# A change to a kernel

A Trainium2 kernel in raw Bass. Each change is traced through the code before it is run; then its result is given, and at the end why.

## The kernel

This version passes the check below. Parts that the changes do not touch are left out, as marked.

~~~python
import math
from contextlib import ExitStack
import concourse.bass as bass
from concourse import mybir
P = 128
GROUP = 4
RING = 8
X_RING = 4
EARLY = 4
C_RING = 4
FIRST, LAST = -10, 4
ROUNDING = 9
class Batch:
    def __init__(self, k):
        self.k = k
    def __add__(self, d):
        return Batch(self.k + d)
    def __sub__(self, d):
        return Batch(self.k - d)
    def exists(self, batches):
        return 0 <= self.k < batches
    def follows(self, batches):
        return self.k >= batches
    def count(self, each, done, unit=1):
        return each * (self.k // unit) + done
class Step:
    def __init__(self, sem, unit=1):
        self.sem, self.unit = sem, unit
    def of(self, batch):
        return self.sem, batch.count(1, 1, self.unit)
def build_kernel(nc, x, ctx, keys, gate_w, gate_b, out_w, ffn_w, s_in, s_k, bias,
                 c_ident, c_gsel, c_hsel, out):
    f32, bf16, fp8, i32 = mybir.dt.float32, mybir.dt.bfloat16, mybir.dt.float8e4, mybir.dt.int32
    ALU, ACT = mybir.AluOpType, mybir.ActivationFunctionType
    B, S, E = x.shape
    NH = gate_w.shape[3] // 2
    DH = E // NH
    T = S // P
    C = E // P
    F = ffn_w.shape[1]
    R = GROUP * NH
    U = 2
    W = DH + 1
    Q = P // 2
    HEAD = 3 * Q
    EPS, LN_EPS = 1e-6, 1e-5
    Q_SCALE = DH ** -0.5
    TOP = 1e17
    N_SCALE = math.sqrt(LN_EPS * DH)
    WIDE_PIECES = C * S // P
    assert (T, C, U, DH) == (2, 4, 2, 64)
    es = ExitStack()
    with es:
        def sb(name, shape, dt=f32):
            return es.enter_context(nc.sbuf_tensor(name, shape, dt))
        def sem(name):
            return es.enter_context(nc.semaphore(name))
        def step(name):
            return Step(sem(name))
        def scan_step(name):
            return Step(sem(name), GROUP)
# ... lines 62 to 78 left out
        ncs = sb("ncs", [R, S])
        ex = sb("ex", [R, 2 * S])
        top_neg = sb("top_neg", [R, 1])
        am = sb("am", [P, 2, 2 * S])
        facs = sb("facs", [P, 2, GROUP, 4, NH])
        k_w = sb("k_w", [P, E])
        dec = sb("dec", [P, 2, 4, U * HEAD])
# ... lines 86 to 103 left out
        ident = sb("ident", [P, P])
        ident_bf = sb("ident_bf", [P, P], bf16)
        gsel = sb("gsel", [P, GROUP, 2 * R])
        hsel_f = sb("hsel_f", [P, R])
        hsel = sb("hsel", [P, R], bf16)
        hsel_neg = sb("hsel_neg", [P, R], bf16)
        later = sb("later", [P, P], bf16)
        w_gates = sb("w_gates", [P, 3, C, 2 * NH])
        w_x = sb("w_x", [P, C, 32])
        w_c = sb("w_c", [P, C, 32])
        b_if = sb("b_if", [P, 1])
# ... lines 115 to 131 left out
        def banks(name, n):
            return es.enter_context(nc.psum_tensor(name, [P, n, 512], f32))
# ... lines 134 to 147 left out
        scan_consts_in, weights_in = sem("scan_consts_in"), sem("weights_in")
        pool_set, dve_set = sem("pool_set"), sem("dve_set")
# ... lines 150 to 157 left out
        z_abs_set, z_exp_set, z_log_set = scan_step("z_abs_set"), scan_step("z_exp_set"), scan_step("z_log_set")
        z_relu_set, ncs_set, a_set, max_set = (scan_step(n) for n in ("z_relu_set", "ncs_set", "a_set", "max_set"))
        exponents = scan_step("exponents")
        rest_set = [scan_step(f"rest_set{i}") for i in range(2)]
        exps_set, facs_turned, facs_kept = scan_step("exps_set"), scan_step("facs_turned"), scan_step("facs_kept")
        keys_weighed, state_summed, state_kept = step("keys_weighed"), step("state_summed"), step("state_kept")
        args = [step(f"args{q}") for q in range(4)]
# ... lines 165 to 183 left out
        block = es.enter_context(nc.Block())
        def slots(slot, *mode):
            for index in range(FIRST, B + LAST):
                slot(Batch(index), *mode)
# ... lines 188 to 192 left out
        def live(b):
            return b.exists(B)
        def scans(b):
            return b.k % GROUP == 0 and b.exists(B)
        def gate_rows(f, t):
            return slice((2 * t + f) * R, (2 * t + f + 1) * R)
        def heads(ap):
            return ap.rearrange("p (h d) -> p h d", d=DH)
        def by_head(ps):
            return ps[:, :, 0:4 * W].rearrange("p u (h w) -> p u h w", w=W)
        def tile_heads(b, t):
            return g_sb[:, b.k % 2, t, :, :].rearrange("p c (u w) -> p u c w", u=U)
        def head_sums(b):
            return g_sb[:, b.k % 2, :, :, 0:U * W:U * W - 1].rearrange("p t c u -> p (t c) u")
        def factors(b, k):
            return facs[:, b.k // GROUP % 2, b.k % GROUP, k, :]
        def values(b, t):
            return c_sb[:, b.k % C_RING, t, :, 1:1 + U * DH]
        N_FFN_W_SET = ROUNDING * C
        N_POOL_SET, N_FIRST_SET, N_SCAN_SET, N_DVE_SET = 8, 11, 14, 25
        N_WIDE = ROUNDING * WIDE_PIECES
        @block.sync
        def _(sp):
            def rows_of(t, b):
                return t[bass.ds(b.k, 1), :, :].rearrange("o (t p) e -> p (o t) e", p=P)
            def begin_x(b):
                r = b.k % X_RING
                if b.follows(X_RING):
                    sp.wait_ge(*q_normed.of(b - X_RING))
                sp.dma_start(x_sb[:, r, :, :], rows_of(x, b)).then_inc(x_in[r], 16)
            def load_x(b):
# ... lines 224 to 229 left out
            def context(b):
                return ctx[bass.ds(b.k, 1), :, :, :, :].rearrange("o p t c e -> p (o t) c e")
            def load_c(b):
                r = b.k % C_RING
                if b.follows(C_RING):
                    sp.wait_ge(*keys_weighed.of(b - C_RING))
                    sp.wait_ge(*summed[1].of(b - C_RING))
                sp.dma_start(c_sb[:, r, :, :, :], context(b)).then_inc(c_in[r], 16)
            def begin_keys(b):
                r = b.k % RING
                if b.follows(RING):
                    sp.wait_ge(*scored[1].of(b - RING))
                sp.dma_start(kT[:, r, :, :], keys[bass.ds(b.k, 1), :, :, :].rearrange("o p c s -> p (o c) s")).then_inc(keys_in[r], 16)
# ... lines 243 to 245 left out
            def load_first(b):
                r = b.k % 2
                if b.follows(2):
                    sp.wait_ge(*summed[1].of(b - 2))
                for t in range(T):
                    rows = slice(t * Q, (t + 1) * Q)
                    sp.dma_start(c_first[rows, r, t, :, :], context(b)[rows, t, :, :]).then_inc(first_in[r], 16)
            def store(b):
                sp.wait_ge(*out_set[1].of(b))
                sp.dma_start(rows_of(out, b), o_sb[:, b.k % 2, :, :]).then_inc(stored, 16)
            sp.dma_start(w_gates[:, :, :, :], gate_w).then_inc(gate_w_in, 16)
            sp.dma_start(ident[:, :], c_ident).then_inc(gate_w_in, 16)
            for col, s in ((0, s_in), (1, s_k)):
                sp.dma_start(sc[:, col:col + 1], s.partition_broadcast(P)).then_inc(scales_in, 16)
            for index in range(EARLY):
                begin_x(Batch(index))
                begin_keys(Batch(index))
                if index == 0:
                    for t, src in ((b_if, gate_b), (hsel_f, c_hsel)):
                        sp.dma_start(t[:, :], src).then_inc(scan_consts_in, 16)
                    sp.dma_start(gsel[:, :, :], c_gsel).then_inc(scan_consts_in, 16)
            sp.dma_start(w_ffn[:, :, :], ffn_w.rearrange("(c p) f -> p c f", p=P)).then_inc(weights_in, 16)
            sp.dma_start(b_ffn[:, :], bias.partition_broadcast(P)).then_inc(weights_in, 16)
            sp.dma_start(w_out[:, :], out_w.partition_broadcast(P)).then_inc(weights_in, 16)
            sp.wait_ge(pool_set, N_POOL_SET)
            def slot(m):
                if live(m + 10):
                    load_x(m + 10)
                if live(m - 2):
                    load_own(m - 2)
                if live(m + 7):
                    load_keys(m + 7)
                if live(m + 1):
                    load_first(m + 1)
                if live(m + 3):
                    load_c(m + 3)
                if live(m - 3):
                    store(m - 3)
            slots(slot)
            sp.wait_ge(stored, 16 * B)
        @block.tensor
        def _(pe):
# ... lines 288 to 304 left out
            def gates(b):
# ... lines 306 to 309 left out
                for w, src, first in ((w_x, qT, True), (w_c, kT, False)):
                    for c in range(C):
                        last = mm(part_ps[32 * c:32 * c + 32, :], w[:, c, :], src[:, r, c, :],
                                  start=first, stop=not first)
                last.then_inc(gates_summed.sem, 1)
            def scan_rows(b):
                pe.wait_ge(*gates_kept.of(b + (GROUP - 1)))
                if not b.follows(GROUP):
                    pe.wait_ge(scan_consts_in, 48)
                if b.follows(GROUP):
                    pe.wait_ge(*facs_kept.of(b - GROUP))
                for j in range(GROUP):
                    for t in range(T):
                        for f in range(2):
                            last = mm(rows_ps[(2 * t + f) * R:(2 * t + f + 1) * R, :], gsel[:, j, f * R:(f + 1) * R],
                                      g_part[:, j, t * P:(t + 1) * P], start=j == 0, stop=j == GROUP - 1)
                last.then_inc(rows_summed.sem, 1)
            def scan_turn(b):
                pe.wait_ge(*exps_set.of(b))
                pe.sem_inc(pe_passed, 1)
                for i in range(4):
                    last = turn(facs_ps[:, i * R:(i + 1) * R], ex[:, i * P:(i + 1) * P], ident[0:R, 0:R])
                last.then_inc(facs_turned.sem, 1)
            def arg(b, q):
                j, g = b.k % GROUP, b.k // GROUP % 2
                row = j * NH + 2 * U * (q // U) + q % U
                tops = am[:, g, :].bitcast(bf16).rearrange("p (s two) -> p s two", two=2)[:, :, 1]
                mine = hsel[:, row:row + U + 1:U]
                out = arg_ps[:, 0:U * HEAD].rearrange("p (h s n) -> p h s n", h=2, s=3)
                low, high = out[0:Q], out[Q:P]
                if q == 0:
                    pe.wait_ge(*rest_set[1].of(b))
                    if not b.follows(1):
                        pe.wait_ge(dve_set, N_SCAN_SET)
                    if b.follows(1):
                        pe.wait_ge(*decays[3].of(b - 1))
                else:
                    pe.wait_ge(*decays[q - 1].of(b))
                two = mine.unsqueeze(2).unsqueeze(3).broadcast_to([P, 2, 2, Q])
                one = mine.unsqueeze(2).broadcast_to([P, 2, Q])
                mm(low[:, :, 0:2, :], tops[:, 0:Q], two, start=True, stop=False)
                mm(high[:, :, 0::2, :], tops[:, 2 * Q:3 * Q], two, start=True, stop=False)
                mm(low[:, :, 2, :], tops[:, 3 * Q:4 * Q], one, start=False, stop=False)
                mm(high[:, :, 1, :], tops[:, Q:2 * Q], one, start=False, stop=False)
                for h in range(2):
                    neg = hsel_neg[:, row + U * h:row + U * h + 1].broadcast_to([P, Q])
                    mm(low[:, h, 0:2, :], neg, tops[:, S:S + 2 * Q], start=False, stop=False)
                    mm(high[:, h, 0::2, :], neg, tops[:, S + 2 * Q:S + 4 * Q], start=False, stop=False)
                    mm(low[:, h, 2, :], neg, tops[:, S + 3 * Q:S + 4 * Q], start=False, stop=False)
                    mm(high[:, h, 1, :], neg, tops[:, S + Q:S + 2 * Q], start=False, stop=False)
                mm(low[:, :, 0::2, :], ident_bf[:, 0:Q], later[:, 0:Q].unsqueeze(1).unsqueeze(2).broadcast_to([P, 2, 2, Q]),
                   start=False, stop=True)
                mm(high[:, :, 0:2, :], ident_bf[:, Q:P], later[:, Q:P].unsqueeze(1).unsqueeze(2).broadcast_to([P, 2, 2, Q]),
                   start=False, stop=True).then_inc(args[q].sem, 1)
            def scores(b, p):
                r = b.k % RING
                if p:
                    pe.wait_ge(*weighted[0].of(b))
                elif b.follows(1):
                    pe.wait_ge(*weighted[1].of(b - 1))
                pe.sem_inc(pe_passed, 1)
                for i in range(2):
                    c = 2 * p + i
                    out = qk_ps[:, :, i * HEAD:(i + 1) * HEAD].rearrange("p u (s n) -> p u s n", s=3)
                    for lower, key, query, n, to in ((True, 0, 0, 2, slice(0, 2)), (False, 2, 2, 2, slice(0, 3, 2)),
                                                     (True, 3, 3, 1, slice(2, 3)), (False, 1, 1, 1, slice(1, 2))):
                        for u in range(U):
                            half = slice(DH * u, DH * u + DH)
                            last = mm(out[0:Q, u, to, :] if lower else out[Q:P, u, to, :],
                                      kT[half, r, c, key * Q:(key + 1) * Q],
                                      qT[half, r, c, query * Q:(query + n) * Q], start=True, stop=True)
                last.then_inc(scored[p].sem, 1)
# ... lines 382 to 446 left out
            def slot(m, wide_z):
                if live(m + 3):
                    arg(m + 3, 0)
                if scans(m + 3):
                    scan_turn(m + 3)
                if live(m + 9):
                    turn_round(m + 9, 1)
                if live(m - 1):
                    ffn(m - 1, 1, wide_z)
                if live(m + 2):
                    within(m + 2, 0)
                if live(m + 3):
                    arg(m + 3, 1)
                    scores(m + 3, 0)
                if live(m + 2):
                    across(m + 2)
                if live(m + 9):
                    gates(m + 9)
                if live(m + 3):
                    arg(m + 3, 2)
                if live(m + 2):
                    within(m + 2, 1)
                if live(m):
                    ffn_turn(m)
                if live(m + 3):
                    arg(m + 3, 3)
                    scores(m + 3, 1)
                if scans(m + 6):
                    scan_rows(m + 6)
                if live(m + 10):
                    turn_round(m + 10, 0)
                if live(m):
                    ffn(m, 0, wide_z)
                if live(m + 3):
                    states(m + 3)
            slots_by_range(pe, slot)
        @block.scalar
        def _(act):
# ... lines 485 to 508 left out
            def keep_heads(b):
                act.wait_ge(*summed[0].of(b))
                if b.follows(2):
                    act.wait_ge(*h_centred[0].of(b - 2))
                af(tile_heads(b, 0), by_head(work_ps), ACT.Copy)
                af(floors_ps.rearrange("p (t h) -> p t h", t=T), facs[:, b.k // GROUP % 2, b.k % GROUP, 0:T, :],
                   ACT.Copy).then_inc(heads_kept[0].sem, 1)
# ... lines 516 to 535 left out
            def scan_abs(b):
                act.wait_ge(*rows_summed.of(b))
                if not b.follows(GROUP):
                    act.wait_ge(dve_set, N_SCAN_SET)
                if b.follows(GROUP):
                    act.wait_ge(*ncs_set.of(b - GROUP))
                for t in range(T):
                    rows = gate_rows(1, t)
                    done = af(z_abs[:, t * P:(t + 1) * P], rows_ps[rows, :], ACT.Abs, bias=b_if[rows, :])
                done.then_inc(z_abs_set.sem, 1)
            def scan_relu(b):
                act.wait_ge(*rows_summed.of(b))
                if not b.follows(GROUP):
                    act.wait_ge(dve_set, N_SCAN_SET)
                if b.follows(GROUP):
                    act.wait_ge(*ncs_set.of(b - GROUP))
                for t in range(T):
                    rows = gate_rows(1, t)
                    done = af(z_relu[:, t * P:(t + 1) * P], rows_ps[rows, :], ACT.Relu, bias=b_neg[rows, :], scale=-1.0)
                done.then_inc(z_relu_set.sem, 1)
            def scan_exp(b):
                act.wait_ge(*z_abs_set.of(b))
                af(z_abs[:, :], z_abs[:, :], ACT.Exp, scale=-1.0).then_inc(z_exp_set.sem, 1)
            def scan_log(b):
                act.wait_ge(*z_exp_set.of(b))
                af(z_abs[:, :], z_abs[:, :], ACT.Ln, bias=1.0).then_inc(z_log_set.sem, 1)
            def scan_exps(b):
                g = b.k // GROUP % 2
                a, mx = am[0:R, g, 0:S], am[0:R, g, S:2 * S]
                act.wait_ge(*exponents.of(b))
                af(ex[:, 0:S], ex[:, 0:S], ACT.Exp)
                af(ex[:, S:S + P], mx[:, P:S], ACT.Exp, scale=-1.0, bias=mx[:, P - 1:P])
                af(ex[:, S + P:2 * S], a[:, 0:P], ACT.Exp, bias=top_neg[:, :]).then_inc(exps_set.sem, 1)
            def keep_facs(b):
                act.wait_ge(*facs_turned.of(b))
# ... lines 571 to 615 left out
            def slot(m):
# ... lines 617 to 620 left out
                if scans(m + 4):
                    scan_abs(m + 4)
                    scan_relu(m + 4)
                if scans(m + 2):
                    scan_exps(m + 2)
                if live(m):
                    normaliser_square(m)
                if live(m + 8):
                    keep_turned(m + 8, 0)
# ... lines 630 to 663 left out
                    x_rstds(m + 10)
                if live(m + 2):
                    decay(m + 2, 2)
                if live(m + 8):
                    keep_gates(m + 8)
            slots(slot)
        @block.vector
        def _(dve):
# ... lines 672 to 674 left out
            def setup(ins):
                done[0] += 1
                ins.then_inc(dve_set, 1)
                dve.wait_ge(dve_set, done[0])
# ... lines 679 to 692 left out
            assert done[0] == N_FIRST_SET
            def scan_constants():
                done[0] = N_FIRST_SET
                dve.wait_ge(scan_consts_in, 48)
                setup(ve.tensor_copy(hsel[:, :], hsel_f[:, :]))
                setup(ts(b_neg[:, :], b_if[:, :], -1.0, None, ALU.mult))
                setup(ts(hsel_neg[:, :], hsel_f[:, :], -1.0, None, ALU.mult))
                assert done[0] == N_SCAN_SET
            def ffn_bias():
                done[0] = N_SCAN_SET
                dve.wait_ge(weights_in, 48)
                for part in range(3):
                    setup(ve.memset(b_rows[32 * part:32 * part + 1, :], 1.0))
                setup(ve.reciprocal(s_rec[:, :], s_out[:, :]))
                setup(ts(f_val, b_ffn[:, :], s_rec[:, :], None, ALU.mult))
                setup(ve.tensor_copy(b_high, f_val))
                setup(tt(f_mag, f_val, b_high, ALU.subtract))
                setup(ve.tensor_copy(b_mid, f_mag))
                setup(ve.tensor_copy(b_parts[0:32, :], b_high[0:32, :]))
                setup(ve.tensor_copy(b_parts[32:64, :], b_mid[32:64, :]))
                setup(tt(b_parts[64:96, :], f_mag[64:96, :], b_mid[64:96, :], ALU.subtract))
                assert done[0] == N_DVE_SET
# ... lines 715 to 724 left out
            def ffn_weights(c):
                steps = [0]
                def step(ins):
                    steps[0] += 1
                    ins.then_inc(ffn_w_set, 1)
                    dve.wait_ge(ffn_w_set, c * ROUNDING + steps[0])
                round_e4m3fn(w_ffn[:, c, :], w_ffn[:, c, :], s_inv[:, 1:2], f_val, f_mag, f_tmp, step)
# ... lines 732 to 747 left out
            def norm_scale(b):
                dve.wait_ge(*x_rstd.of(b))
                if b.follows(2):
                    dve.wait_ge(*q_normed.of(b - 2))
                for t in range(T):
                    done = ts(nb1[:, b.k % 2, t:t + 1], mv1[:, b.k % 2, t, 0:1], r1[:, b.k % 2, t:t + 1], -1.0, ALU.mult, ALU.mult)
                done.then_inc(x_shift.sem, 1)
            def matrix(b, p):
                mine = dec[:, b.k % 2, U * p:U * p + U, :]
                dve.wait_ge(*scored[p].of(b))
                dve.wait_ge(*decays[U * p + 1].of(b))
                tt(mine, qk_ps[:, :, 0:U * HEAD], mine, ALU.mult).then_inc(weighted[p].sem, 1)
            def carried(b):
                dve.wait_ge(*crossed.of(b))
                if b.follows(1):
                    dve.wait_ge(*heads_kept[1].of(b - 1))
                fac = factors(b, 2).rearrange("p (h u) -> p u h", u=U)
                tt(carry[:, :, :, :], by_head(work_ps), fac.unsqueeze(3).broadcast_to([P, U, NH // U, W]),
                   ALU.mult).then_inc(carried_over.sem, 1)
            def keep_heads(b):
                dve.wait_ge(*summed[1].of(b))
                if b.follows(2):
                    dve.wait_ge(*h_centred[1].of(b - 2))
                tt(tile_heads(b, 1), by_head(work_ps), carry[:, :, :, :], ALU.add).then_inc(heads_kept[1].sem, 1)
            def normaliser(b):
                dve.wait_ge(*heads_kept[0].of(b))
                dve.wait_ge(*heads_kept[1].of(b))
                stt(h_n0.rearrange("p (c u) -> p c u", u=U), head_sums(b), -1.0, floors_ps.rearrange("p (c u) -> p c u", u=U),
                    ALU.mult, ALU.max).then_inc(n_floored.sem, 1)
# ... lines 777 to 782 left out
            def head_stats(b, t):
                dve.wait_ge(*heads_kept[t].of(b))
                if b.follows(1):
                    dve.wait_ge(*h_centred[t].of(b - 1))
                    dve.wait_ge(*h_var.of(b - 1))
                for c in range(C):
                    first = t * NH + U * c
                    done = ve.bn_stats(bn_h[:, first:first + U, :].rearrange("p u k -> p (u k)"),
                                       g_sb[:, b.k % 2, t, c, 1:1 + U * DH].rearrange("p (u d) -> p d u", u=U))
                done.then_inc(h_stats[t].sem, 1)
            def head_centre(b, t):
                dve.wait_ge(*h_stats[t].of(b))
                if t == 0 and b.follows(2):
                    dve.wait_ge(*out_set[1].of(b - 2))
                mean = bn_h[:, t * NH:(t + 1) * NH, 1].rearrange("p (c u) -> p c u", u=U)
                tt(x1[:, b.k % 2, t, :].rearrange("p (c u d) -> p c u d", c=C, u=U),
                   g_sb[:, b.k % 2, t, :, 1:1 + U * DH].rearrange("p c (u d) -> p c u d", u=U),
                   mean.unsqueeze(3).broadcast_to([P, C, U, DH]), ALU.subtract).then_inc(h_centred[t].sem, 1)
# ... lines 801 to 814 left out
            def mix_scale(b):
                dve.wait_ge(*m_rstd.of(b))
                if b.follows(1):
                    dve.wait_ge(*z_set.of(b - 1))
                for t in range(T):
                    done = ts(nb2[:, t:t + 1], mv2[:, t, 0:1], r2[:, t:t + 1], -1.0, ALU.mult, ALU.mult)
                done.then_inc(m_shift.sem, 1)
# ... lines 822 to 825 left out
                def step(ins):
                    steps[0] += 1
                    ins.then_inc(wide_steps, 1)
                    if steps[0] < N_WIDE:
                        dve.wait_ge(wide_steps, b.count(N_WIDE, steps[0]))
# ... lines 831 to 847 left out
            def scan_a(b):
                g = b.k // GROUP % 2
                dve.wait_ge(*ncs_set.of(b))
                if b.follows(2 * GROUP):
                    dve.wait_ge(*args[3].of(b - (GROUP + 1)))
                for t in range(T):
                    cols = slice(t * P, (t + 1) * P)
                    done = stt(am[0:R, g, cols], rows_ps[gate_rows(0, t), :], b_if[0:R, :], ncs[:, cols], ALU.add, ALU.add)
                done.then_inc(a_set.sem, 1)
            def scan_max(b):
                g = b.k // GROUP % 2
                a, mx = am[0:R, g, 0:S], am[0:R, g, S:2 * S]
                dve.wait_ge(*a_set.of(b))
                ve.tensor_tensor_scan(mx, a, a, -3.0e38, ALU.max, ALU.max).then_inc(max_set.sem, 1)
            def scan_exponents(b):
                g = b.k // GROUP % 2
                mx = am[0:R, g, S:2 * S]
                dve.wait_ge(*max_set.of(b))
                if b.follows(GROUP):
                    dve.wait_ge(*facs_turned.of(b - GROUP))
                top = am[0:R, g, S + P - 1:S + P]
                ts(top_neg[:, :], top, -1.0, None, ALU.mult)
                tt(ex[:, 0:S], ncs[:, :], mx, ALU.subtract).then_inc(exponents.sem, 1)
            def scan_rest(b, n):
                g = b.k // GROUP % 2
                dve.wait_ge(*(rest_set[0] if n else max_set).of(b))
                if b.follows(2 * GROUP):
                    dve.wait_ge(*args[3].of(b - (GROUP + 1)))
                rows = am[n * R:(n + 1) * R, g, :]
                top = rows.bitcast(bf16).rearrange("p (s two) -> p s two", two=2)[:, :, 1]
                tt(am[(n + 1) * R:(n + 2) * R, g, :], rows, top, ALU.subtract).then_inc(rest_set[n].sem, 1)
            def slot(m, wide_z):
                if m.k == FIRST + 1:
                    scan_constants()
                if m.k == FIRST + 4:
                    ffn_bias()
                if m.k in range(FIRST + 4, FIRST + 4 + C):
                    ffn_weights(m.k - (FIRST + 4))
                if live(m - 1):
                    matrix(m - 1, 1)
                if live(m + 9):
# ... lines 889 to 892 left out
                    finish(m - 4, 1)
                if live(m - 3):
                    mix_stats(m - 3, 1)
                if scans(m + 1):
                    scan_max(m + 1)
                if scans(m + 2):
                    scan_sums(m + 2)
                if live(m - 3):
# ... lines 901 to 908 left out
                    mix_scale(m - 3)
                if live(m - 1):
                    carried(m - 1)
                if scans(m + 1):
                    scan_rest(m + 1, 0)
                if live(m - 2):
                    head_centre(m - 2, 1)
                if live(m):
                    matrix(m, 0)
                if live(m - 1):
                    keep_heads(m - 1)
                    head_stats(m - 1, 0)
                    normaliser(m - 1)
                if scans(m + 1):
                    scan_rest(m + 1, 1)
                if live(m + 8):
                    norm_scale(m + 8)
                if live(m - 1):
# ... lines 927 to 930 left out
                    head_stats(m - 1, 1)
                if scans(m + 2):
                    scan_a(m + 2)
                if live(m - 3) and wide_z:
                    quantise_wide(m - 3)
                if live(m - 3):
                    finish(m - 3, 0)
            slots_by_range(dve, slot)
        @block.gpsimd
        def _(pool):
            pl = nc.gpsimd
            pl.memset(c_first[:, :, :, :, :], 0.0).then_inc(pool_set, 1)
            pl.memset(b_parts[:, :], 0.0).then_inc(pool_set, 1)
            pl.memset(b_rows[:, :], 0.0).then_inc(pool_set, 1)
            pl.memset(w_x[:, :, :], 0.0).then_inc(pool_set, 1)
            pl.memset(am[:, :, :], 0.0).then_inc(pool_set, 1)
            pl.memset(w_c[:, :, :], 0.0).then_inc(pool_set, 1)
            pl.memset(later[:, :], -1e30).then_inc(pool_set, 1)
            pool.wait_ge(pool_set, 7)
            pl.affine_select(out=later[:, :], in_=later[:, :], compare_op=ALU.is_ge, fill=0.0, base=-1,
                             pattern=[[-1, P]], channel_multiplier=1).then_inc(pool_set, 1)
            pool.wait_ge(weights_in, 48)
            def weigh_keys(b):
                pool.wait_ge(*facs_kept.of(b))
                pool.wait_ge(c_in[b.k % C_RING], b.count(16, 16, C_RING))
                if b.follows(1):
                    pool.wait_ge(*state_summed.of(b - 1))
                pl.tensor_tensor(k_w[:, :].rearrange("p (c u d) -> p c u d", c=C, u=U),
                                 values(b, 0).rearrange("p c (u d) -> p c u d", u=U),
                                 factors(b, 3).rearrange("p (c u) -> p c u", u=U).unsqueeze(3).broadcast_to([P, C, U, DH]),
                                 ALU.mult).then_inc(keys_weighed.sem, 1)
            def head_norm(b, t):
                pool.wait_ge(*h_rstd.of(b))
                pool.wait_ge(*h_centred[t].of(b))
                h = heads(x1[:, b.k % 2, t, :])
                pl.tensor_tensor(h, h, h_r[:, t * NH:(t + 1) * NH].unsqueeze(2).broadcast_to([P, NH, DH]), ALU.mult).then_inc(h_normed[t].sem, 1)
            def head_var(b):
                pool.wait_ge(*h_stats[0].of(b))
                pool.wait_ge(*h_stats[1].of(b))
                pool.wait_ge(*n_squared.of(b))
                if b.follows(1):
                    pool.wait_ge(*h_logged.of(b - 1))
                pl.tensor_tensor(h_v[:, :], h_n2[:, :], bn_h[:, :, 2], ALU.add).then_inc(h_var.sem, 1)
            def scale_heads(b, t):
                pool.wait_ge(*h_normed[t].of(b))
                h = x1[:, b.k % 2, t, :]
                pl.tensor_tensor(h, h, w_out[:, :], ALU.mult).then_inc(h_scaled[t].sem, 1)
            def residual(b, t):
                pool.wait_ge(*h_scaled[t].of(b))
                pool.wait_ge(own_in[b.k % 2], b.count(16, 16, 2))
                pl.tensor_tensor(x1[:, b.k % 2, t, :], x1[:, b.k % 2, t, :], o_sb[:, b.k % 2, t, :],
                                 ALU.add).then_inc(x1_set[t].sem, 1)
            def slot(m):
                if live(m + 7):
                    residual(m + 7, 1)
                if live(m + 10):
                    weigh_keys(m + 10)
                if live(m + 8):
                    head_norm(m + 8, 0)
                    scale_heads(m + 8, 0)
                    head_norm(m + 8, 1)
                    scale_heads(m + 8, 1)
                if live(m + 9):
                    head_var(m + 9)
                if live(m + 8):
                    residual(m + 8, 0)
            slots(slot)
def shape_constants(n_heads):
    import numpy as np
    rows = GROUP * n_heads
    ident = np.eye(P, dtype=np.float32)
    gsel = np.zeros((P, GROUP, 2 * rows), np.float32)
    for chunk in range(P // 32):
        for j in range(GROUP):
            for h in range(n_heads):
                gsel[32 * chunk + h, j, j * n_heads + h] = 1
                gsel[32 * chunk + n_heads + h, j, rows + j * n_heads + h] = 1
    hsel = np.zeros((P, rows), np.float32)
    for part in range(3):
        for row in range(rows):
            hsel[part * rows + row, row] = 1
    return {"c_ident": ident, "c_gsel": gsel, "c_hsel": hsel}
def laid_out(ctx):
    import numpy as np
    B, S, E = ctx.shape
    T, C = S // P, E // P
    halves = ctx.reshape(B, T, 2, P // 2, E)
    rows = np.stack([halves[:, 0], halves[:, 1, ::-1]], axis=3)
    ones = np.ones((B, P, T, C, 1), ctx.dtype)
    rows = np.concatenate([ones, rows.reshape(B, P, T, C, P), ones], axis=4)
    columns = ctx.reshape(B, S, C, P).transpose(0, 3, 2, 1)
    return np.ascontiguousarray(rows), np.ascontiguousarray(columns)
def gate_tables(igate_w, igate_b, fgate_w, fgate_b):
    import numpy as np
    both = np.concatenate([igate_w, fgate_w])
    w = both.reshape(both.shape[0], 3, -1, P).transpose(3, 1, 2, 0)
    rows = np.concatenate([np.tile(igate_b, GROUP), np.tile(fgate_b, GROUP)])
    return np.ascontiguousarray(w), np.ascontiguousarray(np.tile(rows, P // rows.size).reshape(P, 1))
GATES = ["igate_w", "igate_b", "fgate_w", "fgate_b"]
INPUTS = ["L0_xattn_out_w", "L0_ffn_kernel", "L0_ffn_input_scale", "L0_ffn_kernel_scale", "L0_ffn_bias"]
def kernel(**inputs):
# ... lines 1032 to 1035 left out
    given = {"x": np.ascontiguousarray(inputs["x"])}
    given["ctx"], given["keys"] = laid_out(inputs["ctx_1024"])
    given["gate_w"], given["gate_b"] = gate_tables(*(inputs[f"L0_xattn_{gate}"] for gate in GATES))
    given.update({name: np.ascontiguousarray(inputs[name]) for name in INPUTS})
    given.update(shape_constants(given["gate_w"].shape[3] // 2))
    arrays, args = {}, []
    for name, a in given.items():
        arrays[f"in_{name}"] = a
        args.append(nc.dram_tensor(f"in_{name}", a.shape, mybir.dt.from_np(a.dtype), kind="ExternalInput").ap())
    args.append(nc.dram_tensor("out_0", given["x"].shape, mybir.dt.float32, kind="ExternalOutput").ap())
# ... lines 1046 to 1049 left out
~~~

## The check

Each version is built for the chip and then run in the instruction-level simulator with its race detector on. The run must end, and the outputs must be finite and agree with the reference within bounds. A version can fail by a data race, a semaphore race, a deadlock, NaN or inf, wrong values, a read of memory that it has not written, or a refusal by the build. The simulator fills memory that was never written with NaN and refuses most reads of bytes that still belong to an earlier tile.

## Change 1, to the kernel above

~~~diff
--- before.py
+++ after.py
@@ -9,6 +9,8 @@
 EARLY = 4
 C_RING = 4
 FIRST, LAST = -10, 4
+CONSTANTS_AT, WEIGHTS_AT = -9, -6
+PART_RING = 2
 ROUNDING = 9
 class Batch:
     def __init__(self, k):
@@ -29,7 +31,7 @@
     def of(self, batch):
         return self.sem, batch.count(1, 1, self.unit)
 def build_kernel(nc, x, ctx, keys, gate_w, gate_b, out_w, ffn_w, s_in, s_k, bias,
-                 c_ident, c_gsel, c_hsel, out):
+                 c_ident, c_gsel, c_keys, c_queries, out):
     f32, bf16, fp8, i32 = mybir.dt.float32, mybir.dt.bfloat16, mybir.dt.float8e4, mybir.dt.int32
     ALU, ACT = mybir.AluOpType, mybir.ActivationFunctionType
     B, S, E = x.shape
@@ -43,6 +45,13 @@
     W = DH + 1
     Q = P // 2
     HEAD = 3 * Q
+    SPAN = 6 * Q
+    PARTS = 3 * NH
+    KEY_ROWS = slice(Q, Q + PARTS)
+    QUERY_ROWS = slice(Q + PARTS, Q + 2 * PARTS)
+    ROWS = Q + 2 * PARTS
+    OWN = 3 * NH * SPAN + SPAN
+    IMAGE = NH * OWN
     EPS, LN_EPS = 1e-6, 1e-5
     Q_SCALE = DH ** -0.5
     TOP = 1e17
@@ -79,7 +88,13 @@
         ncs = sb("ncs", [R, S])
         ex = sb("ex", [R, 2 * S])
         top_neg = sb("top_neg", [R, 1])
-        am = sb("am", [P, 2, 2 * S])
+        am = sb("am", [R, 2, 2 * S])
+        rest = sb("rest", [R, 2 * S])
+        parts = sb("parts", [R, 3, 2 * S], bf16)
+        arg_keys = sb("arg_keys", [ROWS, PART_RING, S], bf16)
+        arg_queries = sb("arg_queries", [ROWS, PART_RING, NH, SPAN], bf16)
+        key_parts = nc.dram_tensor("key_parts", (2, GROUP, NH, 3, S), bf16).ap()
+        query_parts = nc.dram_tensor("query_parts", (2, GROUP, IMAGE), bf16).ap()
         facs = sb("facs", [P, 2, GROUP, 4, NH])
         k_w = sb("k_w", [P, E])
         dec = sb("dec", [P, 2, 4, U * HEAD])
@@ -104,10 +119,6 @@
         ident = sb("ident", [P, P])
         ident_bf = sb("ident_bf", [P, P], bf16)
         gsel = sb("gsel", [P, GROUP, 2 * R])
-        hsel_f = sb("hsel_f", [P, R])
-        hsel = sb("hsel", [P, R], bf16)
-        hsel_neg = sb("hsel_neg", [P, R], bf16)
-        later = sb("later", [P, P], bf16)
         w_gates = sb("w_gates", [P, 3, C, 2 * NH])
         w_x = sb("w_x", [P, C, 32])
         w_c = sb("w_c", [P, C, 32])
@@ -158,7 +169,9 @@
         z_abs_set, z_exp_set, z_log_set = scan_step("z_abs_set"), scan_step("z_exp_set"), scan_step("z_log_set")
         z_relu_set, ncs_set, a_set, max_set = (scan_step(n) for n in ("z_relu_set", "ncs_set", "a_set", "max_set"))
         exponents = scan_step("exponents")
-        rest_set = [scan_step(f"rest_set{i}") for i in range(2)]
+        high_set, rest_set, middle_set, parts_set = (scan_step(n) for n in ("high_set", "rest_set", "middle_set", "parts_set"))
+        blank_in, parts_stored = sem("blank_in"), sem("parts_stored")
+        parts_in = [sem(f"parts_in{r}") for r in range(PART_RING)]
         exps_set, facs_turned, facs_kept = scan_step("exps_set"), scan_step("facs_turned"), scan_step("facs_kept")
         keys_weighed, state_summed, state_kept = step("keys_weighed"), step("state_summed"), step("state_kept")
         args = [step(f"args{q}") for q in range(4)]
@@ -206,11 +219,17 @@
             return g_sb[:, b.k % 2, :, :, 0:U * W:U * W - 1].rearrange("p t c u -> p (t c) u")
         def factors(b, k):
             return facs[:, b.k // GROUP % 2, b.k % GROUP, k, :]
+        def image(g, j):
+            return query_parts[g, j, 0:PARTS * NH * SPAN].rearrange("(p n) -> p n", p=PARTS)
+        def own_columns(g, at, n):
+            own = query_parts[g, :, :].rearrange("j (h o) -> (j h) o", h=NH)[:, 0:3 * NH * SPAN]
+            return own.rearrange("r (n c) -> r n c", n=3)[:, :, at:at + n]
         def values(b, t):
             return c_sb[:, b.k % C_RING, t, :, 1:1 + U * DH]
         N_FFN_W_SET = ROUNDING * C
-        N_POOL_SET, N_FIRST_SET, N_SCAN_SET, N_DVE_SET = 8, 11, 14, 25
+        N_POOL_SET, N_FIRST_SET, N_SCAN_SET, N_DVE_SET = 5, 11, 12, 23
         N_WIDE = ROUNDING * WIDE_PIECES
+        N_PARTS, N_BLANK = 16 * 4, 16 * (2 * PART_RING + 2)
         @block.sync
         def _(sp):
             def rows_of(t, b):
@@ -250,6 +269,24 @@
                 for t in range(T):
                     rows = slice(t * Q, (t + 1) * Q)
                     sp.dma_start(c_first[rows, r, t, :, :], context(b)[rows, t, :, :]).then_inc(first_in[r], 16)
+            def store_parts(b):
+                g = b.k // GROUP % 2
+                sp.wait_ge(*parts_set.of(b))
+                if b.follows(2 * GROUP):
+                    for last in range(1, PART_RING + 1):
+                        before = b - (GROUP + last)
+                        sp.wait_ge(parts_in[before.k % PART_RING], before.count(32, 32, PART_RING))
+                sp.dma_start(key_parts[g, :, :, :, :].rearrange("j h n s -> (j h) n s"), parts[:, :, 0:S]).then_inc(parts_stored, 16)
+                for to, at, n in ((0, 0, S), (S, Q, Q), (S + Q, 3 * Q, Q)):
+                    sp.dma_start(own_columns(g, to, n), parts[:, :, S + at:S + at + n]).then_inc(parts_stored, 16)
+            def load_parts(b):
+                r, g, j = b.k % PART_RING, b.k // GROUP % 2, b.k % GROUP
+                sp.wait_ge(parts_stored, b.count(N_PARTS, N_PARTS, GROUP))
+                if b.follows(PART_RING):
+                    sp.wait_ge(*args[3].of(b - PART_RING))
+                sp.dma_start(arg_keys[KEY_ROWS, r, :], key_parts[g, j, :, :, :].rearrange("h n s -> (h n) s")).then_inc(parts_in[r], 16)
+                sp.dma_start(arg_queries[QUERY_ROWS, r, :, :].rearrange("p h s -> p (h s)"),
+                             image(g, j)).then_inc(parts_in[r], 16)
             def store(b):
                 sp.wait_ge(*out_set[1].of(b))
                 sp.dma_start(rows_of(out, b), o_sb[:, b.k % 2, :, :]).then_inc(stored, 16)
@@ -261,9 +298,15 @@
                 begin_x(Batch(index))
                 begin_keys(Batch(index))
                 if index == 0:
-                    for t, src in ((b_if, gate_b), (hsel_f, c_hsel)):
-                        sp.dma_start(t[:, :], src).then_inc(scan_consts_in, 16)
+                    sp.dma_start(b_if[:, :], gate_b).then_inc(scan_consts_in, 16)
                     sp.dma_start(gsel[:, :, :], c_gsel).then_inc(scan_consts_in, 16)
+            for r in range(PART_RING):
+                sp.dma_start(arg_keys[:, r, :], c_keys).then_inc(blank_in, 16)
+                sp.dma_start(arg_queries[:, r, :, :].rearrange("p h s -> p (h s)"), c_queries).then_inc(blank_in, 16)
+            for g in range(2):
+                sp.dma_start(query_parts[g, :, 0:PARTS * NH * SPAN],
+                             c_queries[QUERY_ROWS, :].rearrange("p n -> (p n)").unsqueeze(0).broadcast_to([GROUP, PARTS * NH * SPAN])).then_inc(blank_in, 16)
+            sp.wait_ge(blank_in, N_BLANK)
             sp.dma_start(w_ffn[:, :, :], ffn_w.rearrange("(c p) f -> p c f", p=P)).then_inc(weights_in, 16)
             sp.dma_start(b_ffn[:, :], bias.partition_broadcast(P)).then_inc(weights_in, 16)
             sp.dma_start(w_out[:, :], out_w.partition_broadcast(P)).then_inc(weights_in, 16)
@@ -279,6 +322,10 @@
                     load_first(m + 1)
                 if live(m + 3):
                     load_c(m + 3)
+                if live(m + 1):
+                    load_parts(m + 1)
+                if scans(m + 2):
+                    store_parts(m + 2)
                 if live(m - 3):
                     store(m - 3)
             slots(slot)
@@ -315,7 +362,7 @@
             def scan_rows(b):
                 pe.wait_ge(*gates_kept.of(b + (GROUP - 1)))
                 if not b.follows(GROUP):
-                    pe.wait_ge(scan_consts_in, 48)
+                    pe.wait_ge(scan_consts_in, 32)
                 if b.follows(GROUP):
                     pe.wait_ge(*facs_kept.of(b - GROUP))
                 for j in range(GROUP):
@@ -331,36 +378,22 @@
                     last = turn(facs_ps[:, i * R:(i + 1) * R], ex[:, i * P:(i + 1) * P], ident[0:R, 0:R])
                 last.then_inc(facs_turned.sem, 1)
             def arg(b, q):
-                j, g = b.k % GROUP, b.k // GROUP % 2
-                row = j * NH + 2 * U * (q // U) + q % U
-                tops = am[:, g, :].bitcast(bf16).rearrange("p (s two) -> p s two", two=2)[:, :, 1]
-                mine = hsel[:, row:row + U + 1:U]
+                r = b.k % PART_RING
+                first = 2 * U * (q // U) + q % U
+                mine = slice(first, first + U + 1, U)
                 out = arg_ps[:, 0:U * HEAD].rearrange("p (h s n) -> p h s n", h=2, s=3)
                 low, high = out[0:Q], out[Q:P]
                 if q == 0:
-                    pe.wait_ge(*rest_set[1].of(b))
-                    if not b.follows(1):
-                        pe.wait_ge(dve_set, N_SCAN_SET)
+                    pe.wait_ge(parts_in[r], b.count(32, 32, PART_RING))
                     if b.follows(1):
                         pe.wait_ge(*decays[3].of(b - 1))
                 else:
                     pe.wait_ge(*decays[q - 1].of(b))
-                two = mine.unsqueeze(2).unsqueeze(3).broadcast_to([P, 2, 2, Q])
-                one = mine.unsqueeze(2).broadcast_to([P, 2, Q])
-                mm(low[:, :, 0:2, :], tops[:, 0:Q], two, start=True, stop=False)
-                mm(high[:, :, 0::2, :], tops[:, 2 * Q:3 * Q], two, start=True, stop=False)
-                mm(low[:, :, 2, :], tops[:, 3 * Q:4 * Q], one, start=False, stop=False)
-                mm(high[:, :, 1, :], tops[:, Q:2 * Q], one, start=False, stop=False)
-                for h in range(2):
-                    neg = hsel_neg[:, row + U * h:row + U * h + 1].broadcast_to([P, Q])
-                    mm(low[:, h, 0:2, :], neg, tops[:, S:S + 2 * Q], start=False, stop=False)
-                    mm(high[:, h, 0::2, :], neg, tops[:, S + 2 * Q:S + 4 * Q], start=False, stop=False)
-                    mm(low[:, h, 2, :], neg, tops[:, S + 3 * Q:S + 4 * Q], start=False, stop=False)
-                    mm(high[:, h, 1, :], neg, tops[:, S + Q:S + 2 * Q], start=False, stop=False)
-                mm(low[:, :, 0::2, :], ident_bf[:, 0:Q], later[:, 0:Q].unsqueeze(1).unsqueeze(2).broadcast_to([P, 2, 2, Q]),
-                   start=False, stop=True)
-                mm(high[:, :, 0:2, :], ident_bf[:, Q:P], later[:, Q:P].unsqueeze(1).unsqueeze(2).broadcast_to([P, 2, 2, Q]),
-                   start=False, stop=True).then_inc(args[q].sem, 1)
+                tops = arg_queries[:, r, mine, :].rearrange("p h (s n) -> p h s n", n=Q)
+                mm(low[:, :, 0:2, :], arg_keys[:, r, 0:Q], tops[:, :, 0:2, :], start=True, stop=True)
+                mm(high[:, :, 0::2, :], arg_keys[:, r, 2 * Q:3 * Q], tops[:, :, 2:4, :], start=True, stop=True)
+                mm(low[:, :, 2, :], arg_keys[:, r, 3 * Q:4 * Q], tops[:, :, 5, :], start=True, stop=True)
+                mm(high[:, :, 1, :], arg_keys[:, r, Q:2 * Q], tops[:, :, 4, :], start=True, stop=True).then_inc(args[q].sem, 1)
             def scores(b, p):
                 r = b.k % RING
                 if p:
@@ -559,6 +592,14 @@
             def scan_log(b):
                 act.wait_ge(*z_exp_set.of(b))
                 af(z_abs[:, :], z_abs[:, :], ACT.Ln, bias=1.0).then_inc(z_log_set.sem, 1)
+            def parts_high(b):
+                act.wait_ge(*max_set.of(b))
+                if b.follows(GROUP):
+                    act.wait_ge(parts_stored, b.count(N_PARTS, 0, GROUP))
+                af(parts[:, 0, :], am[:, b.k // GROUP % 2, :], ACT.Copy).then_inc(high_set.sem, 1)
+            def parts_middle(b):
+                act.wait_ge(*rest_set.of(b))
+                af(parts[:, 1, :], rest[:, :], ACT.Copy).then_inc(middle_set.sem, 1)
             def scan_exps(b):
                 g = b.k // GROUP % 2
                 a, mx = am[0:R, g, 0:S], am[0:R, g, S:2 * S]
@@ -621,8 +662,12 @@
                 if scans(m + 4):
                     scan_abs(m + 4)
                     scan_relu(m + 4)
+                if scans(m + 3):
+                    parts_high(m + 3)
                 if scans(m + 2):
                     scan_exps(m + 2)
+                if scans(m + 3):
+                    parts_middle(m + 3)
                 if live(m):
                     normaliser_square(m)
                 if live(m + 8):
@@ -693,10 +738,8 @@
             assert done[0] == N_FIRST_SET
             def scan_constants():
                 done[0] = N_FIRST_SET
-                dve.wait_ge(scan_consts_in, 48)
-                setup(ve.tensor_copy(hsel[:, :], hsel_f[:, :]))
+                dve.wait_ge(scan_consts_in, 32)
                 setup(ts(b_neg[:, :], b_if[:, :], -1.0, None, ALU.mult))
-                setup(ts(hsel_neg[:, :], hsel_f[:, :], -1.0, None, ALU.mult))
                 assert done[0] == N_SCAN_SET
             def ffn_bias():
                 done[0] = N_SCAN_SET
@@ -849,7 +892,8 @@
                 g = b.k // GROUP % 2
                 dve.wait_ge(*ncs_set.of(b))
                 if b.follows(2 * GROUP):
-                    dve.wait_ge(*args[3].of(b - (GROUP + 1)))
+                    dve.wait_ge(*rest_set.of(b - 2 * GROUP))
+                    dve.wait_ge(*exps_set.of(b - 2 * GROUP))
                 for t in range(T):
                     cols = slice(t * P, (t + 1) * P)
                     done = stt(am[0:R, g, cols], rows_ps[gate_rows(0, t), :], b_if[0:R, :], ncs[:, cols], ALU.add, ALU.add)
@@ -868,21 +912,13 @@
                 top = am[0:R, g, S + P - 1:S + P]
                 ts(top_neg[:, :], top, -1.0, None, ALU.mult)
                 tt(ex[:, 0:S], ncs[:, :], mx, ALU.subtract).then_inc(exponents.sem, 1)
-            def scan_rest(b, n):
-                g = b.k // GROUP % 2
-                dve.wait_ge(*(rest_set[0] if n else max_set).of(b))
-                if b.follows(2 * GROUP):
-                    dve.wait_ge(*args[3].of(b - (GROUP + 1)))
-                rows = am[n * R:(n + 1) * R, g, :]
-                top = rows.bitcast(bf16).rearrange("p (s two) -> p s two", two=2)[:, :, 1]
-                tt(am[(n + 1) * R:(n + 2) * R, g, :], rows, top, ALU.subtract).then_inc(rest_set[n].sem, 1)
             def slot(m, wide_z):
-                if m.k == FIRST + 1:
+                if m.k == CONSTANTS_AT:
                     scan_constants()
-                if m.k == FIRST + 4:
+                if m.k == WEIGHTS_AT:
                     ffn_bias()
-                if m.k in range(FIRST + 4, FIRST + 4 + C):
-                    ffn_weights(m.k - (FIRST + 4))
+                if m.k in range(WEIGHTS_AT, WEIGHTS_AT + C):
+                    ffn_weights(m.k - WEIGHTS_AT)
                 if live(m - 1):
                     matrix(m - 1, 1)
                 if live(m + 9):
@@ -909,8 +945,6 @@
                     mix_scale(m - 3)
                 if live(m - 1):
                     carried(m - 1)
-                if scans(m + 1):
-                    scan_rest(m + 1, 0)
                 if live(m - 2):
                     head_centre(m - 2, 1)
                 if live(m):
@@ -919,8 +953,6 @@
                     keep_heads(m - 1)
                     head_stats(m - 1, 0)
                     normaliser(m - 1)
-                if scans(m + 1):
-                    scan_rest(m + 1, 1)
                 if live(m + 8):
                     norm_scale(m + 8)
                 if live(m - 1):
@@ -943,12 +975,7 @@
             pl.memset(b_parts[:, :], 0.0).then_inc(pool_set, 1)
             pl.memset(b_rows[:, :], 0.0).then_inc(pool_set, 1)
             pl.memset(w_x[:, :, :], 0.0).then_inc(pool_set, 1)
-            pl.memset(am[:, :, :], 0.0).then_inc(pool_set, 1)
             pl.memset(w_c[:, :, :], 0.0).then_inc(pool_set, 1)
-            pl.memset(later[:, :], -1e30).then_inc(pool_set, 1)
-            pool.wait_ge(pool_set, 7)
-            pl.affine_select(out=later[:, :], in_=later[:, :], compare_op=ALU.is_ge, fill=0.0, base=-1,
-                             pattern=[[-1, P]], channel_multiplier=1).then_inc(pool_set, 1)
             pool.wait_ge(weights_in, 48)
             def weigh_keys(b):
                 pool.wait_ge(*facs_kept.of(b))
@@ -959,6 +986,14 @@
                                  values(b, 0).rearrange("p c (u d) -> p c u d", u=U),
                                  factors(b, 3).rearrange("p (c u) -> p c u", u=U).unsqueeze(3).broadcast_to([P, C, U, DH]),
                                  ALU.mult).then_inc(keys_weighed.sem, 1)
+            def scan_rest(b):
+                pool.wait_ge(*high_set.of(b))
+                if b.follows(GROUP):
+                    pool.wait_ge(*parts_set.of(b - GROUP))
+                pl.tensor_tensor(rest[:, :], am[:, b.k // GROUP % 2, :], parts[:, 0, :], ALU.subtract).then_inc(rest_set.sem, 1)
+            def parts_low(b):
+                pool.wait_ge(*middle_set.of(b))
+                pl.tensor_tensor(parts[:, 2, :], rest[:, :], parts[:, 1, :], ALU.subtract).then_inc(parts_set.sem, 1)
             def head_norm(b, t):
                 pool.wait_ge(*h_rstd.of(b))
                 pool.wait_ge(*h_centred[t].of(b))
@@ -994,8 +1029,11 @@
                     head_var(m + 9)
                 if live(m + 8):
                     residual(m + 8, 0)
+                if scans(m + 11):
+                    scan_rest(m + 11)
+                    parts_low(m + 11)
             slots(slot)
-def shape_constants(n_heads):
+def shape_constants(n_heads, half):
     import numpy as np
     rows = GROUP * n_heads
     ident = np.eye(P, dtype=np.float32)
@@ -1005,11 +1043,18 @@
             for h in range(n_heads):
                 gsel[32 * chunk + h, j, j * n_heads + h] = 1
                 gsel[32 * chunk + n_heads + h, j, rows + j * n_heads + h] = 1
-    hsel = np.zeros((P, rows), np.float32)
-    for part in range(3):
-        for row in range(rows):
-            hsel[part * rows + row, row] = 1
-    return {"c_ident": ident, "c_gsel": gsel, "c_hsel": hsel}
+    block, parts = P // 2, 3 * n_heads
+    own = np.repeat(np.eye(n_heads, dtype=np.float32), 3, axis=0)
+    earlier = np.where(np.arange(block)[:, None] > np.arange(block)[None, :], np.float32(-1e30), np.float32(0))
+    keys = np.zeros((block + 2 * parts, 4, block), np.float32)
+    keys[:block] = np.eye(block, dtype=np.float32)[:, None, :]
+    keys[block + parts:] = -1
+    queries = np.zeros((block + 2 * parts, n_heads, 6, block), np.float32)
+    for masked in (0, 2, 4, 5):
+        queries[:block, :, masked, :] = earlier[:, None, :]
+    queries[block:block + parts] = own[:, :, None, None]
+    return {"c_ident": ident, "c_gsel": gsel, "c_keys": keys.reshape(-1, 4 * block).astype(half),
+            "c_queries": queries.reshape(block + 2 * parts, -1).astype(half)}
 def laid_out(ctx):
     import numpy as np
     B, S, E = ctx.shape
@@ -1037,7 +1082,7 @@
     given["ctx"], given["keys"] = laid_out(inputs["ctx_1024"])
     given["gate_w"], given["gate_b"] = gate_tables(*(inputs[f"L0_xattn_{gate}"] for gate in GATES))
     given.update({name: np.ascontiguousarray(inputs[name]) for name in INPUTS})
-    given.update(shape_constants(given["gate_w"].shape[3] // 2))
+    given.update(shape_constants(given["gate_w"].shape[3] // 2, given["L0_ffn_kernel"].dtype))
     arrays, args = {}, []
     for name, a in given.items():
         arrays[f"in_{name}"] = a
~~~

### Trace

1. Hunks in order.
 - `CONSTANTS_AT, WEIGHTS_AT = -9, -6` and `PART_RING = 2` are added; `FIRST, LAST = -10, 4` is unchanged.
 - The signature takes `c_keys, c_queries` for `c_hsel`. Sizes `SPAN`, `PARTS`, `KEY_ROWS`, `QUERY_ROWS`, `ROWS`, `OWN`, `IMAGE` are added.
 - `am` shrinks to R rows. New SBUF tensors are `rest`, `parts`, `arg_keys` and `arg_queries`; new DRAM tensors are `key_parts` and `query_parts`. The `hsel` family and `later` go.
 - `rest_set[2]` becomes `high_set`, `rest_set`, `middle_set`, `parts_set`; `blank_in`, `parts_stored` and `parts_in[2]` are added.
 - Helpers `image` and `own_columns` are added; `N_POOL_SET` is 5, `N_SCAN_SET` 12, `N_DVE_SET` 23.
 - Sync gets blank loads, `store_parts` and `load_parts`.
 - Tensor: `scan_rows` waits for 32; `arg` becomes four matmuls into `arg_ps`.
 - Scalar gets `parts_high` and `parts_middle` at m+3.
 - Vector loses `scan_rest` and two setups; `scan_a` has new waits.
 - Pool loses `am` and `later`, and gains `scan_rest` and `parts_low` at m+11.
 - `shape_constants` and the call change.

2. Sizes. `E` is 512 (C = 4) and DH is 64, so NH = 8, R = 32, Q = 64, S = 256. PARTS = 24, KEY_ROWS is 64:88, QUERY_ROWS is 88:112, ROWS = 112, SPAN = 384, OWN = 9216 + 384 = 9600, IMAGE = 76800. Row 3h+n of the image, own head h, starts at (3h+n)·3072 + 384h = 9600h + 3072n, which is what `own_columns` gives. The last element is 7·9600 + 2·3072 + 383 = 73727, inside the 73728 filled. The layout is right.

3. Does the new `arg` compute the same function? The six query blocks are mx 0, 1, 2, 3, 1, 3 from `((0, 0, S), (S, Q, Q), (S + Q, 3 * Q, Q))`. Low slots 0 and 1 use key block 0 with queries 0 and 1; low slot 2 uses key 3 with query 3; high slots 0 and 2 use key 2 with queries 2 and 3; high slot 1 uses key 1 with query 1. Masked blocks 0, 2, 4, 5 hit low 0, high 0, high 1, low 2, as the removed `later` matmuls did. Each matmul has `start=True` and nothing accumulates, so the Trainium skill's PSUM rule that a first matmul clears bits but not data leaves the sibling columns intact.

4. Constant counts. Pool memsets are now `c_first`, `b_parts`, `b_rows`, `w_x`, `w_c`: 5. Vector setup is 11 + 1 = 12, then 3 + 8 = 11 more, giving 23. Scan constants are `b_if` and `gsel`: 32. Blank DMAs are 2·2 + 2 = 6, or 96, equal to `N_BLANK`. All agree.

5. Can DMA counts be met early? `store_parts` raises `parts_stored` by 4·16 = 64 a group, and `load_parts(4)` waits for 128 before the stores of group 8 are issued at sync slot 6. `parts_in[r]` rises by 32 a batch; batch b+2 waits `args[3]` of b. Each wait therefore covers whole transfers.

6. Are the rings safe against overwriting? `am`: `scan_a(8)` waits `rest_set` and `exps_set` of 0, which cover Pool, and Scalar through `high_set`. `parts`: `parts_high(4)` waits `parts_stored` at 64. `rest`: `scan_rest(4)` waits `parts_set` of 0. These closures assume that each step runs for each group, which the next step tests.

7. Does every group's Pool work run? The loop is `for index in range(FIRST, B + LAST): slot(Batch(index), *mode)`, so Pool's first m is -10. The added lines are `if scans(m + 11): scan_rest(m + 11)` and `parts_low(m + 11)`. `scans` requires `b.k % GROUP == 0 and b.exists(B)`.
 - m = -10: m+11 = 1, and 1 % 4 is not 0, so nothing runs.
 - m = -9 and m = -8: 2 and 3, nothing.
 - m = -7: 4, the first call, if B exceeds 4.
 Batch 0 would need m = -11, which the loop never visits. Neither `scan_rest(0)` nor `parts_low(0)` is ever issued, and no prologue call stands before `slots(slot)`.

8. Who waits for batch 0? `parts_middle(0)` runs in Scalar slot m = -3 with `act.wait_ge(*rest_set.of(b))`, value 1·(0//4) + 1 = 1. `rest_set` is raised only by Pool's `scan_rest`. Could `scan_rest(4)` raise it instead? It starts with `pool.wait_ge(*high_set.of(b))`, value 2, and the second `high_set` increment is `parts_high(4)`, in Scalar slot 1, after the blocked slot -3. It cannot.

9. Pool does not even get that far. In slot -10 it issues `weigh_keys(0)`, which waits `facs_kept.of(0)`. By its name and wait that follows `facs_turned`, which follows `exps_set` from `scan_exps(0)` in Scalar slot -2. Scalar is stopped in slot -3, so `exps_set` stays 0, `scan_turn(0)` on Tensor waits for ever, and Pool stays in its first slot. `keep_facs` is partly left out, but step 8 closes the cycle without it.

10. Sync stops too: `store_parts(0)` in slot -2 waits `parts_set` at 1, which only `parts_low` raises. `load_parts(0)` waits `parts_stored` at 64, and `arg(0, 0)` waits `parts_in[0]` at 32. No output is stored.

11. Remaining places. Pool operands `am`, `parts` and `rest` are SBUF, so the rule against PSUM on Pool is kept. The constants' dtype comes from `L0_ffn_kernel`; the SP queue cannot cast, so bf16 is needed there, and its dtype is not printed. Neither is how the builder splits the 73728-element broadcast row; neither is counted as a fault.

12. Weighing. The layouts, counts and rings hold, but Pool's offset of 11 lies outside a loop that starts at -10. The missing batch 0 leaves Scalar, Pool, Tensor and Sync waiting on every schedule, before any wrong number could be stored. The forecast is a hang.

Verdict before the run: it deadlocks (chance of passing: 3 in 100).

### Result

The version deadlocked.

~~~text
DeadlockException: Deadlock detected!
simulate(): machine quiescent with 15 timeline(s) still parked — deadlock:
  Core 0: ACT waits for PL, PL waits for ACT.
  The program has branches, so an instruction said to be still to come may never run.
  Core 0: ACT is stuck at I-47491 (Activation, kernel.py:602): rest_set (Sem150) is 0 and must be >= 1. PL I-93092 (TensorTensor, kernel.py:993) would add 1, but comes 35 instructions after I-93033, where PL is stuck; 30 more instructions would add to it.
  Core 0: PL is stuck at I-93033 (EventSemaphore, just before kernel.py:985): facs_kept (Sem159) is 0 and must be >= 1. ACT I-47522 (Activation, kernel.py:614) would add 1, but comes 19 instructions after I-47491, where ACT is stuck; 31 more instructions would add to it.
  Core 0: DVE is stuck at I-83979 (EventSemaphore, just before kernel.py:796): x_rstd (Sem131) is 7 and must be
~~~

## Trying a fix

Steps 7 to 9 found it: `rest_set` is 0 and `facs_kept` is 0. Batch 0 needs a Pool prologue. At batch 4, `parts_middle(4)` also stands before `normaliser_square(1)`, likely needed by Pool's `head_var(1)` and `head_norm(1, 0)`, which precede `scan_rest(4)`; both sides need reordering.

~~~diff
--- before.py
+++ after.py
@@ -663,10 +663,6 @@
                     scan_abs(m + 4)
                     scan_relu(m + 4)
-                if scans(m + 3):
-                    parts_high(m + 3)
                 if scans(m + 2):
                     scan_exps(m + 2)
-                if scans(m + 3):
-                    parts_middle(m + 3)
                 if live(m):
                     normaliser_square(m)
@@ -712,4 +708,7 @@
                 if live(m + 8):
                     keep_gates(m + 8)
+                if scans(m + 3):
+                    parts_high(m + 3)
+                    parts_middle(m + 3)
             slots(slot)
         @block.vector
@@ -1021,4 +1020,7 @@
                 if live(m + 10):
                     weigh_keys(m + 10)
+                if scans(m + 11):
+                    scan_rest(m + 11)
+                    parts_low(m + 11)
                 if live(m + 8):
                     head_norm(m + 8, 0)
@@ -1030,7 +1032,6 @@
                 if live(m + 8):
                     residual(m + 8, 0)
-                if scans(m + 11):
-                    scan_rest(m + 11)
-                    parts_low(m + 11)
+            scan_rest(Batch(0))
+            parts_low(Batch(0))
             slots(slot)
 def shape_constants(n_heads, half):
~~~

The prologue raises `rest_set` and `parts_set` for batch 0 before `weigh_keys(0)`. For batch 4, Scalar finishes slot 1, with `normaliser_square(1)`, before the splits, and Pool splits after `residual(0, 1)` and `weigh_keys(3)`, ahead of `head_norm(1, 0)`. Counts stay the same. The risk is a left-out Scalar step in slot 1 that needs later Pool or Tensor work, or a fault that the hang hid; the printed order leaves room for neither cycle. Chance of passing: 72 in 100.

The patched version passed the check.

The run confirms that Pool's prologue and the new placements work together; they were not tried apart, and the patched version was not run on a chip. That both sides "need reordering" is not proven: it rests on left-out lines, a guess marked "likely". The patch cures the hang and keeps the change. In the slots, Pool now makes each split before `head_norm`, and Scalar makes its splits after `keep_gates`.

## Why change 1 failed

A slot loop that starts at m = -10 can reach batch 0 only through an offset of at most 10. The rule comes from `range(FIRST, B + LAST)` and from `scans`, which rejects 1, 2 and 3. Before the change Vector made the splits at `scans(m + 1)`, inside that reach.

A wait is met only by an increment that is issued and reached. The semaphores order real engines, so a chip would hang too.

The trace in hindsight. The forecast was right: step 7 decided it, and step 8 holds. One detail of step 9 is false: Tensor does not wait in `scan_turn(0)`, because it stops before that, in slot -4, where `turn_round(5, 1)` waits `kept[0]` at 6, and `keep_turned(5, 0)` stands behind the blocked `parts_middle(0)` in Scalar slot -3. Step 9 leaned on names for `keep_facs`; the message bears it out. Step 11's two doubts, the dtype and the broadcast row, are on lines that the patched version keeps, so its pass settles them for the simulator.

The trace left out a likely second cycle, which no run showed alone. `parts_high(4)` and `parts_middle(4)` stood before `normaliser_square(1)` in Scalar slot 1, while `head_var(1)`, in Pool slot -8, stood before `scan_rest(4)` and waits `n_squared`. `parts_high(4)` matters too: it waits `max_set`, and `scan_max(4)` stands behind `mix_stats(0, 1)`, which likely waits `residual(0, 1)`, behind `head_var(1)` on Pool. The patch moves both Scalar steps.

To carry over. When work is added to a pipelined slot loop at a new offset, check that the loop's first index plus that offset is not past batch 0, or that a prologue does the work of the batches that the loop skips. Then check that nothing before it on the same engine waits on work that comes after its consumer.
